# A change to a kernel

A Trainium2 kernel in raw Bass. Each change is traced through the code before it is run; then its result is given, and at the end why.

## The inputs

From the reference program:

~~~python
kernel_name = 'mk_cond_seq_d1_seqx_r2_b22e02'
~~~

The reference program's inputs, by name, type and shape:

~~~text
x: float32 [2, 2048, 576]
cond_1152: float32 [2, 576]
L0_cond_W_qkv: float32 [576, 1728]
L0_cond_b_qkv: float32 [1728]
L0_cond_W_proj: float32 [576, 576]
L0_cond_b_proj: float32 [576]
L0_cond_W_fc1: float32 [576, 2304]
L0_cond_b_fc1: float32 [2304]
L0_cond_W_fc2: float32 [2304, 576]
L0_cond_b_fc2: float32 [576]
L0_cond_W_ada: float32 [576, 3456]
L0_cond_b_ada: float32 [3456]
~~~

## The kernel

This version passes the check below. Parts that the changes do not touch are left out, as marked.

~~~python
from contextlib import ExitStack
import numpy as np
import concourse.bass as bass
from concourse import mybir
F = mybir.dt.float32
R = mybir.dt.float32r
ALU = mybir.AluOpType
ACT = mybir.ActivationFunctionType
AX = mybir.AxisListType
B = 2
L = 2048
C = 576
H = 16
D = 36
FF = 2304
T = B * L
EPS = 1e-6
SCALE = float(D) ** -0.5
CH = 512
NCH = T // CH
KT = 5
NF = 2 * C // 128
HALF = C // 2
VW = 64 + D + 1
SPLIT = (0, 1, 2, 3, 4, 5, 6, 8, 9, 10, 11, 12, 13, 14)
ON_POOL = (1, 4, 6, 9, 11, 13)
class Counter:
    def __init__(self, sem):
        self.sem = sem
        self.n = 0
    def now(self):
        return (self, self.n)
class Queues:
    def __init__(self):
        self.q = {e: [] for e in ("sync", "tensor", "vector", "scalar", "gpsimd")}
    def put(self, eng, fn, waits=(), inc=None, by=1):
        if inc is not None:
            inc.n += by
        self.q[eng].append(([w for w in waits if w is not None], fn, inc, by))
        return inc.now() if inc is not None else None
    def run(self, eng, e):
        seen = {}
        for waits, fn, inc, by in self.q[eng]:
            for c, v in waits:
                if v > 0 and seen.get(c, 0) < v:
                    e.wait_ge(c.sem, v)
                    seen[c] = v
            ins = fn(e)
            if inc is not None:
                ins.then_inc(inc.sem, by)
    def emit(self, nc):
        with nc.Block() as block:
            for name in self.q:
                def body(e, name=name):
                    self.run(name, e)
                blocks = {"sync": block.sync, "tensor": block.tensor, "vector": block.vector,
                                "scalar": block.scalar, "gpsimd": block.gpsimd}
                blocks[name](body)
class Scope:
    def __init__(self, nc, ctx, tag, sems):
        self.nc, self.ctx, self.tag, self.sems = nc, ctx, tag, sems
    def sb(self, name, shape, dt=F):
        return self.ctx.enter_context(self.nc.sbuf_tensor(f"{self.tag}_{name}", shape, dt))
    def ps(self, name, shape):
        return self.ctx.enter_context(self.nc.psum_tensor(f"{self.tag}_{name}", shape, F))
    def sem(self, name):
        return Counter(self.sems.enter_context(self.nc.semaphore(f"{self.tag}_s_{name}")))
def drain(q, counters):
    for c in counters:
        q.q["sync"].append(([c.now()], lambda e: None, None, 0))
def finish(q):
    out = q.q["sync"]
    while out and out[-1][2] is None:
        out.pop()
def split_rows(q, s, W, wh, wl, wm, wr, c0, nc_, stg, s_ld, s_hi, s_lo, s_z, free):
    toks = []
    z = q.put("vector", lambda e: e.memset(wr[64:128, :].bitcast(F), 0.0), (), s_z)
    for kt in range(KT):
        b = kt % 2
        w = stg[b]
        if kt < 4:
            ld = q.put("sync", lambda e, kt=kt, w=w: e.dma_start(w[:, 0:nc_], W[kt * 128:kt * 128 + 128, c0:c0 + nc_]),
                       (free[b],), s_ld[b], 16)
            hi = q.put("scalar", lambda e, kt=kt, w=w: e.activation(wh[:, kt, :], w[:, 0:nc_], ACT.Copy), (ld,), s_hi)
            lo = q.put("vector", lambda e, kt=kt, w=w: e.tensor_tensor(
                wl[:, kt, :], w[:, 0:nc_], wh[:, kt, :].bitcast(F), ALU.subtract), (ld, hi), s_lo)
        else:
            q.put("sync", lambda e, w=w: e.dma_start(w[0:64, 0:nc_], W[512:576, c0:c0 + nc_]), (free[b],), s_ld[b], 16)
            ld = q.put("sync", lambda e, w=w: e.dma_start(w[64:128, 0:nc_], W[512:576, c0:c0 + nc_]), (free[b],),
                       s_ld[b], 16)
            hi = q.put("scalar", lambda e, w=w: e.activation(wm[:, :], w[:, 0:nc_], ACT.Copy), (ld,), s_hi)
            lo = q.put("vector", lambda e, w=w: e.tensor_tensor(
                wr[0:64, :], w[0:64, 0:nc_], wm[0:64, :].bitcast(F), ALU.subtract), (ld, hi), s_lo)
        free[b] = lo
        toks += [lo, hi]
    return [toks[-2], toks[-1], z]
def passes(wh, wl, wm, wr, hh, lo, wsl, tsl):
    out = []
    for kt in range(4):
        out += [(wh[:, kt, wsl], hh[:, kt, tsl]), (wh[:, kt, wsl], lo[:, kt, tsl]), (wl[:, kt, wsl], hh[:, kt, tsl])]
    out += [(wm[:, wsl], hh[:, 4, tsl]), (wr[:, wsl], hh[:, 4, tsl])]
    return out
def passes_t(wh, wl, wm, wr, hh, lo, wsl, tsl):
    out = []
    for kt in range(4):
        out += [(hh[:, kt, tsl], wh[:, kt, wsl]), (hh[:, kt, tsl], wl[:, kt, wsl]), (lo[:, kt, tsl], wh[:, kt, wsl])]
    out += [(hh[:, 4, tsl], wm[:, wsl]), (hh[:, 4, tsl], wr[:, wsl])]
    return out
def program(nc, x, cond, W_qkv, b_qkv, W_proj, b_proj, W_fc1, b_fc1, W_fc2, b_fc2, W_ada, b_ada, out):
    xf = x.rearrange("b l c -> (b l) c")
    of = out.rearrange("b l c -> (b l) c")
    def dram(name, shape):
        return nc.dram_tensor(name, shape, F, kind="Internal").ap()
    qkh = dram("qkh", [2 * C, T])
    qkl = dram("qkl", [2 * C, T])
    vd = dram("vd", [T, H * (D + 1)])
# ... lines 117 to 121 left out
    gd = dram("gd", [2, 2, C])
    with ExitStack() as top:
        P = Scope(nc, top, "g", top)
        ident = P.sb("ident", [128, 128])
# ... lines 126 to 132 left out
        with ExitStack() as ctx:
            A = Scope(nc, ctx, "a", top)
# ... lines 135 to 147 left out
def phase_setup(nc, P, ident, adaT, eps, bq, sc, ks0, wh, wl, wm, wr, cond, W_ada, b_ada, W_qkv, b_qkv):
    with ExitStack() as ctx:
        S = Scope(nc, ctx, "s", P.sems)
# ... lines 151 to 160 left out
        s_c, s_b, s_bq = S.sem("c"), S.sem("b"), S.sem("bq")
# ... lines 162 to 179 left out
        for kt in range(KT):
# ... lines 181 to 192 left out
        for kt in range(KT):
# ... lines 194 to 214 left out
        q.emit(nc)
def phase_qkv(nc, A, ident, adaT, eps, bq, sc, qs0, ks0, mx, gd, wh, wl, wm, wr, xf, W_ada, b_ada, b_qkv, qkh, qkl,
              vd):
    q = Queues()
# ... lines 219 to 226 left out
    xn = A.sb("xn", [128, 4, 640])
    st = A.sb("st", [128, 4, 2, 6])
    mv = A.sb("mv", [128, 4, 2])
    sd = A.sb("sd", [128, 4])
    rs = A.sb("rs", [128, 4])
    hf = [A.sb(f"hf{i}", [128, CH]) for i in range(2)]
    hh = [A.sb(f"hh{i}", [128, KT, CH], R) for i in range(2)]
    lo = [A.sb(f"lo{i}", [128, 4, CH], R) for i in range(2)]
    tf = [A.sb(f"tf{i}", [128, CH]) for i in range(2)]
    th = [A.sb(f"th{i}", [128, CH], R) for i in range(2)]
# ... lines 237 to 239 left out
    pt = [A.ps(f"pt{i}", [128, 512]) for i in range(2)]
    pm = [A.ps(f"pm{i}", [128, 512]) for i in range(4)]
    s_x = [A.sem(f"x{i}") for i in range(2)]
    s_bv, s_st, s_sd, s_rs, s_xn = A.sem("bv"), A.sem("st"), A.sem("sd"), A.sem("rs"), A.sem("xn")
    s_tp, s_hf, s_hh, s_lo = A.sem("tp"), A.sem("hf"), A.sem("hh"), A.sem("lo")
# ... lines 245 to 251 left out
    free = {"x": [None, None], "xn": None, "pt": [None, None], "hf": [None, None], "h": [None, None],
            "pm": [None] * 4, "tf": [None, None], "tl": [None, None], "vc": [None, None], "rs": None}
    ready = {}
    n_pt = [0]
    n_pm = [0]
    def load(c):
        i = c % 2
        return q.put("sync", lambda e: e.dma_start(
            xin[i][:, :, :], xf[c * CH:(c + 1) * CH, :].rearrange("(t p) c -> p t c", p=128)), (free["x"][i],),
            s_x[i], 16)
# ... lines 262 to 271 left out
        trs = q.put("vector", lambda e: e.reciprocal(rs[:, :], sd[:, :]), (tsd,), s_rs)
# ... lines 273 to 283 left out
        for kt in range(KT):
# ... lines 285 to 348 left out
        for dst, src, r in ((qs0, qkh, 0), (qs0, qkl, 36), (qs0, qkh, 72), (ks0, qkh, 0), (ks0, qkh, 36),
                            (ks0, qkl, 72)):
# ... lines 351 to 353 left out
        for _ in range(5):
# ... lines 355 to 365 left out
    for _ in prepare(0):
# ... lines 367 to 369 left out
        nxt = prepare(c + 1) if c + 1 < NCH else iter(())
# ... lines 371 to 423 left out
        for _ in nxt:
            pass
    for _ in top0:
# ... lines 427 to 429 left out
def phase_attention(nc, A, ident, qs0, ks0, mx, qkh, qkl, vd, aod):
    q = Queues()
    NB = 3
    NH = B * H
    qs = [qs0] + [A.sb(f"qs{i}", [128, L], R) for i in range(1, NB)]
    ks = [ks0] + [A.sb(f"ks{i}", [128, L], R) for i in range(1, NB)]
    vf = [A.sb(f"vf{i}", [128, 16, VW]) for i in range(2)]
    vs = [A.sb(f"vs{i}", [128, 16, VW], R) for i in range(2)]
    NP = 7
    NR = 6
    pt = [A.sb(f"pt{i}", [128, 1024]) for i in range(NP)]
    ph = [A.sb(f"ph{i}", [128, 1024], R) for i in range(NR)]
    pl = [A.sb(f"pl{i}", [128, 1024], R) for i in range(NR)]
    oa = A.sb("oa", [D + 1, 1024])
    ob = A.sb("ob", [D + 1, 1024])
# ... lines 445 to 449 left out
    ml = A.sb("ml", [16, 128], R)
    st = [A.ps(f"st{i}", [128, 1024]) for i in range(2)]
    op = A.ps("op", [128, 1024])
    sp = [A.ps(f"sp{i}", [128, 512]) for i in range(2)]
    s_qk = [A.sem(f"qk{i}") for i in range(NB)]
    s_v = [A.sem(f"v{i}") for i in range(2)]
    s_m = [A.sem(f"m{i}") for i in range(NB)]
    s_ao = [A.sem(f"ao{i}") for i in range(2)]
    s_ini, s_vs, s_s, s_mx, s_nm, s_mt, s_mh = (A.sem("ini"), A.sem("vs"), A.sem("s"), A.sem("mx"), A.sem("nm"),
                                                A.sem("mt"), A.sem("mh"))
    s_plg = A.sem("plg")
    s_st, s_p, s_ph, s_pl, s_pv = A.sem("st"), A.sem("p"), A.sem("ph"), A.sem("pl"), A.sem("pv")
    s_oe, s_oc, s_ot, s_rc, s_an = A.sem("oe"), A.sem("oc"), A.sem("ot"), A.sem("rc"), A.sem("an")
    for i in range(1, NB):
        q.put("vector", lambda e, i=i: e.memset(ks[i][96:128, :].bitcast(F), 1.0), (), s_ini)
    for i in range(2):
        q.put("vector", lambda e, i=i: e.memset(vf[i][:, :, :], 0.0), (), s_ini)
        q.put("vector", lambda e, i=i: e.memset(vs[i][:, :, :].bitcast(F), 0.0), (), s_ini)
    ini = s_ini.now()
    free = {"qk": [None] * NB, "v": [None, None], "vs": [None, None], "st": [None, None], "pt": [None] * NP,
            "ph": [None] * NR, "sp": [None, None], "op": None, "mx": None, "nm": None, "mh": None,
            "oa": None, "oc": None, "rc": None, "ao": [None, None]}
    tqk, tv, tvs, tm_ = {}, {}, {}, {}
    n_sp, n_ph = [0], [0]
    def load(h):
        i, b, hd = h % NB, h // H, h % H
        sl = slice(b * L, (b + 1) * L)
        for dst, src, r in ((qs, qkh, 0), (qs, qkl, 36), (qs, qkh, 72), (ks, qkh, 0), (ks, qkh, 36), (ks, qkl, 72)):
            f0 = hd * D + (C if dst is ks else 0)
            tqk[h] = q.put("sync", lambda e, dst=dst, src=src, r=r, f0=f0: e.dma_start(
                dst[i][r:r + D, :].bitcast(F), src[f0:f0 + D, sl]), (ini, free["qk"][i]), s_qk[i], 16)
    def load_v(h):
        b, hd, v = h // H, h % H, h % 2
        sl = slice(b * L, (b + 1) * L)
        tv[h] = q.put("sync", lambda e: e.dma_start(
            vf[v][:, :, 0:D + 1],
            vd[sl, hd * (D + 1):(hd + 1) * (D + 1)].rearrange("(k p) d -> p k d", p=128)), (ini, free["v"][v]),
            s_v[v], 16)
    def split_v(h):
        v = h % 2
        t = q.put("vector", lambda e: e.tensor_copy(vs[v][:, :, 0:D + 1], vf[v][:, :, 0:D + 1]),
                  (ini, tv[h], free["v"][v]), s_vs)
        tvs[h] = q.put("vector", lambda e: e.tensor_tensor(
            vs[v][:, :, 64:VW], vf[v][:, :, 0:D + 1], vs[v][:, :, 0:D + 1].bitcast(F), ALU.subtract), (t,), s_vs)
    def slot():
        j = n_sp[0] % 2
        n_sp[0] += 1
        return j
    def score_max(h, n):
        qb, k4 = n // 4, n % 4
        i, j = h % NB, slot()
        t = q.put("tensor", lambda e: e.matmul(
            sp[j][:, :], qs[i][0:108, qb * 128:qb * 128 + 128], ks[i][0:108, k4 * 512:k4 * 512 + 512], start=True,
            stop=True), (tqk[h], free["sp"][j]), s_s)
        free["sp"][j] = q.put("vector", lambda e: e.tensor_reduce(mx[:, qb, k4:k4 + 1], sp[j][:, :], AX.X, ALU.max),
                              (t, free["mx"]), s_mx)
    def row_max(h):
        t = q.put("vector", lambda e: e.tensor_reduce(nm[:, :], mx[:, :, :], AX.X, ALU.max, negate=True),
                  (s_mx.now(), free["nm"]), s_nm)
        free["mx"] = t
        return t
    def max_rows(h, t):
        i, j = h % NB, slot()
        t = q.put("tensor", lambda e: e.transpose(sp[j][0:16, 0:128], nm[:, :], ident[:, :]), (t, free["sp"][j]), s_mt)
        free["nm"] = t
        t1 = q.put("vector", lambda e: e.tensor_copy(mh[:, :], sp[j][0:16, 0:128]), (t, free["mh"]), s_mh)
        t2 = q.put("vector", lambda e: e.tensor_tensor(ml[:, :], sp[j][0:16, 0:128], mh[:, :].bitcast(F),
                                                       ALU.subtract), (t1, free["mh"]), s_mh)
        free["sp"][j] = t2
        q.put("sync", lambda e: e.dma_start(qs[i][108:109, :].bitcast(F), mh[:, :].bitcast(F)),
              (t1,), s_m[i], 16)
        tm_[h] = q.put("sync", lambda e: e.dma_start(qs[i][109:110, :].bitcast(F), ml[:, :].bitcast(F)), (t2,),
                       s_m[i], 16)
        free["mh"] = tm_[h]
    pend = {}
    def scores_t(g):
        h, u, kb = g // 32, (g // 16) % 2, g % 16
        i, j = h % NB, g % 2
        for a in range(2):
            t = q.put("tensor", lambda e, a=a: e.matmul(
                st[j][:, a * 512:a * 512 + 512], ks[i][0:110, kb * 128:kb * 128 + 128],
                qs[i][0:110, u * 1024 + a * 512:u * 1024 + a * 512 + 512], start=True, stop=True),
                (ini, tqk[h], tm_[h], free["st"][j]), s_st if a else None)
        return t
    def exps(g, t):
        j, p = g % 2, g % NP
        tp = q.put("scalar", lambda e: e.activation(pt[p][:, :], st[j][:, :], ACT.Exp, scale=SCALE),
                   (t, free["pt"][p]), s_p)
        free["st"][j] = tp
        pend[g] = (None, tp, tp)
    def high(g):
        p, tp = g % NP, pend[g][1]
        r = n_ph[0] % NR
        n_ph[0] += 1
        th = q.put("scalar", lambda e: e.activation(ph[r][:, :], pt[p][:, :], ACT.Copy), (tp, free["ph"][r]), s_ph)
        pend[g] = (r, th, None)
    def low(g):
        p = g % NP
        r, th, _ = pend[g]
        pool = g % 16 in ON_POOL
        tl = q.put("gpsimd" if pool else "vector", lambda e: e.tensor_tensor(
            pl[r][:, :], pt[p][:, :], ph[r][:, :].bitcast(F), ALU.subtract), (th, free["ph"][r]),
            s_plg if pool else s_pl)
        free["pt"][p] = tl
        pend[g] = (r, th, tl)
    def pv(g):
        h, kb = g // 32, g % 16
        v, p = h % 2, g % NP
        r, t0, t1 = pend.pop(g)
        first, last = kb == 0, kb == 15
        if r is None:
            parts = [(vf[v][:, kb, :], pt[p], t0)]
        else:
            parts = [(vs[v][:, kb, :], ph[r], t0), (vs[v][:, kb, :], pl[r], t1)]
        for n, (w, m, tk) in enumerate(parts):
            for a in range(2):
                t = q.put("tensor", lambda e, w=w, m=m, a=a, n=n: e.matmul(
                    op[0:VW, a * 512:a * 512 + 512], w, m[:, a * 512:a * 512 + 512],
                    start=first and n == 0, stop=last and n == len(parts) - 1),
                    (tk, tvs[h], free["op"] if first else None), s_pv)
                if n == len(parts) - 1 and a == 1:
                    if r is None:
                        free["pt"][p] = t
                    else:
                        free["ph"][r] = t
                    if last and (g // 16) % 2 == 1:
                        free["v"][v] = t
                yield t
    def o_out(g, t):
        free["op_src"] = t
        q.put("scalar", lambda e: e.activation(oa[:, :], op[64:VW, :], ACT.Copy), (t, free["oa"]), s_oe)
        t = q.put("scalar", lambda e: e.activation(ob[:, :], op[0:D + 1, :], ACT.Copy), (t, free["oa"]), s_oe)
        free["op"] = t
        t = q.put("gpsimd", lambda e: e.tensor_tensor(oc[:, :], oa[:, :], ob[:, :], ALU.add), (t, free["oc"]), s_oc)
        free["oa"] = t
        return t
    def o_norm(g, t):
        h, u = g // 32, (g // 16) % 2
        b, hd = h // H, h % H
        j, k = slot(), (g // 16) % 2
        for n in range(8):
            tt = q.put("tensor", lambda e, n=n: e.transpose(sp[j][:, n * 37:n * 37 + 37], oc[:, n * 128:n * 128 + 128],
                                                            ident[0:37, 0:37]), (t, free["sp"][j]), s_ot)
        free["oc"] = tt
        view = sp[j][:, 0:296].rearrange("p (n d) -> p n d", d=37)
        t1 = q.put("vector", lambda e: e.reciprocal(rc[:, :], view[:, :, D]), (tt, free["rc"]), s_rc)
        t2 = q.put("vector", lambda e: e.tensor_tensor(
            ao[k][:, :, :], view[:, :, 0:D], rc[:, :].unsqueeze(2).to_broadcast([128, 8, D]), ALU.mult),
            (t1, free["ao"][k]), s_an)
        free["sp"][j] = t2
        free["rc"] = t2
        r0 = b * L + u * 1024
        free["ao"][k] = q.put("sync", lambda e: e.dma_start(
            aod[r0:r0 + 1024, hd * D:(hd + 1) * D].rearrange("(n p) d -> p n d", p=128), ao[k][:, :, :]), (t2,),
            s_ao[k], 16)
    tqk[0] = None
    late = row_max(0)
    load(1)
    load_v(0)
    max_rows(0, late)
    split_v(0)
    G = NH * 32
    LAG = 4
    LEAD = 6
    todo = [64]
    def maxima(n, upto):
        while n > 0 and todo[0] < min(upto, NH * 64):
            h, k = divmod(todo[0], 64)
            score_max(h, k)
            todo[0] += 1
            n -= 1
            if k == 63:
                rows.append((h, row_max(h)))
    rows = []
    maxima(2 * LEAD, 64 + 2 * LEAD)
    done = {}
    for g in range(G + LAG + 4):
        h, s = g // 32, g % 32
        upto = 2 * (g + 1) + 64 + 2 * LEAD
        late = rows.pop() if rows else None
        if g < G:
            if s == 0 and h + 2 < NH:
                load(h + 2)
            if h + 1 < NH and s == LAG + 1:
                load_v(h + 1)
            t = scores_t(g)
            exps(g, t)
            if s == 31:
                free["qk"][h % NB] = t
        if 0 <= g - 1 < G and (g - 1) % 16 in SPLIT:
            high(g - 1)
        maxima(1, upto)
        tl = None
        now = []
        if 0 <= g - LAG < G and (g - LAG) % 16 == 1:
            now.append(g - LAG - 1)
        if 0 <= g - LAG < G and (g - LAG) % 16:
            now.append(g - LAG)
        for k in now:
            for n, tl in enumerate(pv(k)):
                if n == 0:
                    maxima(1, upto)
        maxima(1, upto)
        if late is not None:
            max_rows(*late)
        if g in done:
            o_norm(*done.pop(g))
        if 0 <= g - 2 < G and (g - 2) % 16 in SPLIT:
            low(g - 2)
        if tl is not None and (g - LAG) % 16 == 15:
            done[g + 3] = (g - LAG, o_out(g - LAG, tl))
        if g < G and h + 1 < NH and s == 16:
            split_v(h + 1)
    drain(q, s_ao + s_m + s_qk + s_v)
    q.emit(nc)
def phase_proj(nc, A, ident, adaT, eps, gd, xf, aod, W_proj, b_proj, b_fc2, hth, htl, y1):
    q = Queues()
    wh = A.sb("wh", [128, 4, C], R)
    wl = A.sb("wl", [128, 4, C], R)
    wm = A.sb("wm", [128, C], R)
    wr = A.sb("wr", [128, C], R)
    stg = [A.sb(f"stg{i}", [128, C]) for i in range(2)]
    gt = A.sb("gt", [128, 2, 2, C])
    bb = A.sb("bb", [128, 2, C])
    gb = A.sb("gb", [128, 2, 2, C])
    ai = [A.sb(f"ai{i}", [128, 4, 640]) for i in range(2)]
    xi = [A.sb(f"xi{i}", [128, 4, C]) for i in range(2)]
    x1 = [A.sb(f"x1{i}", [128, 4, C]) for i in range(2)]
    xo = A.sb("xo", [128, 4, C])
    ug = [A.sb(f"ug{i}", [128, HALF]) for i in range(2)]
    xn = A.sb("xn", [128, 4, 640])
    st = A.sb("st", [128, 4, 2, 6])
    mv = A.sb("mv", [128, 4, 2])
    sd = A.sb("sd", [128, 4])
    rs = A.sb("rs", [128, 4])
    ah = [A.sb(f"ah{i}", [128, KT, CH], R) for i in range(2)]
    al = [A.sb(f"al{i}", [128, 4, CH], R) for i in range(2)]
    hf = [A.sb(f"hf{i}", [128, CH]) for i in range(2)]
    hh = A.sb("hh", [128, KT, CH], R)
    hl = A.sb("hl", [128, 4, CH], R)
    pt = [A.ps(f"pt{i}", [128, 512]) for i in range(4)]
    pm = [A.ps(f"pm{i}", [128, 512]) for i in range(4)]
    s_w = [A.sem(f"w{i}") for i in range(2)]
    s_whi, s_wlo, s_z, s_bc, s_gb = A.sem("whi"), A.sem("wlo"), A.sem("z"), A.sem("bc"), A.sem("gb")
    s_a = [A.sem(f"a{i}") for i in range(2)]
    s_x = [A.sem(f"x{i}") for i in range(2)]
    s_tp, s_ah, s_al, s_mm, s_ug, s_xg, s_x1 = (A.sem("tp"), A.sem("ah"), A.sem("al"), A.sem("mm"), A.sem("ug"),
                                                A.sem("xg"), A.sem("xa"))
    s_st, s_sd, s_rs, s_xn, s_xo, s_hf, s_hh, s_hl = (A.sem("st"), A.sem("sd"), A.sem("rs"), A.sem("xn"), A.sem("xo"),
                                                      A.sem("hf"), A.sem("hh"), A.sem("hl"))
    s_y, s_ho = A.sem("y"), A.sem("ho")
    tw = split_rows(q, A, W_proj, wh, wl, wm, wr, 0, C, stg, s_w, s_whi, s_wlo, s_z, [None, None])
    for g in range(2):
        for b in range(2):
            q.put("sync", lambda e, g=g, b=b: e.dma_start(gt[:, g, b, :], gd[g, b, :].partition_broadcast(128)), (),
                  s_bc, 16)
    for g, src in enumerate((b_proj, b_fc2)):
        tbc = q.put("sync", lambda e, g=g, src=src: e.dma_start(bb[:, g, :], src.partition_broadcast(128)), (),
                    s_bc, 16)
    for g in range(2):
        for b in range(2):
            tgb = q.put("gpsimd", lambda e, g=g, b=b: e.tensor_tensor(gb[:, g, b, :], gt[:, g, b, :], bb[:, g, :],
                                                                      ALU.mult), (tbc,), s_gb)
    free = {"ai": [None, None], "xi": [None, None], "pt": [None] * 4, "pm": [None] * 4, "ah": [None, None], "ug": [None, None],
            "x1": [None, None], "xo": None, "xn": None, "rs": None, "hf": [None, None], "hh": None}
    n_pt, n_pm, n_ug = [0], [0], [0]
    tx1 = {}
    ta_, txg_, tah_ = {}, {}, {}
    def load(c):
        i = c % 2
        rows = slice(c * CH, (c + 1) * CH)
        q.put("sync", lambda e: e.dma_start(ai[i][:, :, 0:C], aod[rows, :].rearrange("(t p) c -> p t c", p=128)),
              (free["ai"][i],), s_a[i], 16)
        ta_[c] = q.put("sync", lambda e: e.dma_start(
            ai[i][:, :, C:640], aod[rows, 512:C].rearrange("(t p) c -> p t c", p=128)), (free["ai"][i],), s_a[i], 16)
        tx = q.put("sync", lambda e: e.dma_start(xi[i][:, :, :], xf[rows, :].rearrange("(t p) c -> p t c", p=128)),
                   (free["xi"][i],), s_x[i], 16)
        for t in range(4):
            txg_[c] = q.put("gpsimd", lambda e, t=t: e.tensor_tensor(
                xi[i][:, t, :], xi[i][:, t, :], gb[:, 0, c // (NCH // 2), :], ALU.add), (tx, tgb), s_xg)
    def turn(c):
        i = c % 2
        for kt in range(KT):
            j = n_pt[0] % 4
            n_pt[0] += 1
            for t in range(4):
                ttp = q.put("tensor", lambda e, t=t, kt=kt, j=j: e.transpose(
                    pt[j][:, t * 128:t * 128 + 128], ai[i][:, t, kt * 128:kt * 128 + 128], ident[:, :]),
                    (ta_[c], free["pt"][j]), s_tp)
            tah = q.put("scalar", lambda e, kt=kt, j=j: e.activation(ah[i][:, kt, :], pt[j][:, :], ACT.Copy),
                        (ttp, free["ah"][i]), s_ah)
            if kt < 4:
                tal = q.put("vector", lambda e, kt=kt, j=j: e.tensor_tensor(
                    al[i][:, kt, :], pt[j][:, :], ah[i][:, kt, :].bitcast(F), ALU.subtract), (tah, free["ah"][i]),
                    s_al)
            else:
                tal = q.put("vector", lambda e, kt=kt, j=j: e.tensor_tensor(
                    ah[i][64:128, kt, :], pt[j][64:128, :], ah[i][64:128, kt, :].bitcast(F), ALU.subtract), (tah,),
                    s_al)
            free["pt"][j] = tal
            if kt == KT - 1:
                free["ai"][i] = ttp
                tah_[c] = [tah, tal]
            yield
    def project(c):
        i, b = c % 2, c // (NCH // 2)
        for t in range(4):
            for n2 in range(2):
                m, k = n_pm[0] % 4, n_ug[0] % 2
                n_pm[0] += 1
                n_ug[0] += 1
                cs = slice(n2 * HALF, (n2 + 1) * HALF)
                for n, (w, a) in enumerate(passes_t(wh, wl, wm, wr, ah[i], al[i], cs, slice(t * 128, t * 128 + 128))):
                    tm = q.put("tensor", lambda e, w=w, a=a, n=n, m=m: e.matmul(
                        pm[m][:, 0:HALF], w, a, start=n == 0, stop=n == 13),
                        tw + tah_[c] + [free["pm"][m]], s_mm if n == 13 else None)
                tu = q.put("vector", lambda e, m=m, k=k, cs=cs: e.tensor_tensor(
                    ug[k][:, :], pm[m][:, 0:HALF], gt[:, 0, b, cs], ALU.mult), (tm, tbc, free["ug"][k]), s_ug)
                free["pm"][m] = tu
                t1 = q.put("gpsimd", lambda e, t=t, k=k, cs=cs: e.tensor_tensor(
                    x1[i][:, t, cs], ug[k][:, :], xi[i][:, t, cs], ALU.add), (tu, txg_[c], free["x1"][i]), s_x1)
                free["ug"][k] = t1
                if t == 3 and n2 == 1:
                    free["ah"][i] = tm
                    free["xi"][i] = t1
                    tx1[c] = t1
                yield
    def second(c):
        i, b = c % 2, c // (NCH // 2)
        rows = slice(c * CH, (c + 1) * CH)
        for t in range(4):
            for g in range(2):
                ts = q.put("vector", lambda e, t=t, g=g: e.bn_stats(
                    st[:, t, g, :], x1[i][:, t, g * HALF:(g + 1) * HALF]), (tx1[c], free["rs"]), s_st)
            ts = q.put("vector", lambda e, t=t: e.bn_aggr(mv[:, t, :], st[:, t, :, :]), (ts, free["xn"]), s_st)
        yield
        tsd = q.put("scalar", lambda e: e.activation(sd[:, :], mv[:, :, 1], ACT.Sqrt, bias=eps[:, 0:1]), (ts,), s_sd)
        trs = q.put("vector", lambda e: e.reciprocal(rs[:, :], sd[:, :]), (tsd,), s_rs)
        free["rs"] = trs
        yield
        for t in range(4):
            for a, z, d in ((0, C, 0), (512, C, C)):
                txn = q.put("vector", lambda e, t=t, a=a, z=z, d=d: e.tensor_scalar(
                    xn[:, t, d:d + z - a], x1[i][:, t, a:z], mv[:, t, 0:1], rs[:, t:t + 1], ALU.subtract, ALU.mult),
                    (trs, free["xn"]), s_xn)
            txo = q.put("gpsimd", lambda e, t=t: e.tensor_tensor(xo[:, t, :], x1[i][:, t, :], gb[:, 1, b, :], ALU.add),
                        (tx1[c], tgb, free["xo"]), s_xo)
            yield
        free["x1"][i] = txn
        free["xo"] = q.put("scalar", lambda e: e.dma_start(y1[rows, :].rearrange("(t p) c -> p t c", p=128),
                                                         xo[:, :, :]), (txo,), s_y, 16)
        for kt in range(KT):
            j, k = n_pt[0] % 4, kt % 2
            n_pt[0] += 1
            for t in range(4):
                ttp = q.put("tensor", lambda e, t=t, kt=kt, j=j: e.transpose(
                    pt[j][:, t * 128:t * 128 + 128], xn[:, t, kt * 128:kt * 128 + 128], ident[:, :]),
                    (txn, free["pt"][j]), s_tp)
            thf = q.put("scalar", lambda e, kt=kt, j=j, k=k: e.activation(
                hf[k][:, :], pt[j][:, :], ACT.Identity, bias=adaT[:, 3, kt, b:b + 1], scale=adaT[:, 4, kt, b:b + 1]),
                (ttp, free["hf"][k]), s_hf)
            free["pt"][j] = thf
            thh = q.put("scalar", lambda e, kt=kt, k=k: e.activation(hh[:, kt, :], hf[k][:, :], ACT.Copy),
                        (thf, free["hh"]), s_hh)
            if kt < 4:
                thl = q.put("vector", lambda e, kt=kt, k=k: e.tensor_tensor(
                    hl[:, kt, :], hf[k][:, :], hh[:, kt, :].bitcast(F), ALU.subtract), (thh, free["hh"]), s_hl)
            else:
                thl = q.put("vector", lambda e, kt=kt, k=k: e.tensor_tensor(
                    hh[64:128, kt, :], hf[k][64:128, :], hh[64:128, kt, :].bitcast(F), ALU.subtract), (thh,), s_hl)
            free["hf"][k] = thl
            yield
        free["xn"] = ttp
        q.put("scalar", lambda e: e.dma_start(hth[:, :, rows].rearrange("k p t -> p k t"), hh[:, :, :].bitcast(F)),
              (thh, thl), s_ho, 16)
        free["hh"] = q.put("scalar", lambda e: e.dma_start(htl[:, :, rows].rearrange("k p t -> p k t"),
                                                         hl[:, :, :].bitcast(F)), (thl,), s_ho, 16)
    load(0)
    for _ in turn(0):
        pass
    for c in range(NCH + 1):
        if c + 1 < NCH:
            load(c + 1)
        main = project(c) if c < NCH else iter(())
        nxt = turn(c + 1) if c + 1 < NCH else iter(())
        prev = second(c - 1) if c > 0 else iter(())
        for _ in range(2):
            next(prev, None)
        for _ in main:
            next(nxt, None)
            next(prev, None)
            next(prev, None)
        for _ in nxt:
            pass
        for _ in prev:
            pass
    drain(q, s_w + s_a + s_x + [s_bc, s_y, s_ho])
    q.emit(nc)
def phase_mlp(nc, A, gd, hth, htl, y1, y2, of, W_fc1, b_fc1, W_fc2):
    NT = FF // 2 // 128
    FH = FF // 2
    q = Queues()
# ... lines 852 to 857 left out
    stg = [A.sb(f"stg{i}", [128, C]) for i in range(4)]
    b1 = A.sb("b1", [128, FF // 128])
    gt = A.sb("gt", [128, 2, C])
    hh = [A.sb(f"hh{i}", [128, KT, CH], R) for i in range(2)]
    hl = [A.sb(f"hl{i}", [128, 4, CH], R) for i in range(2)]
    af = [A.sb(f"af{i}", [128, CH]) for i in range(2)]
    ah = A.sb("ah", [128, NT, CH], R)
    al = A.sb("al", [128, NT, CH], R)
    yi = [A.sb(f"yi{i}", [128, C]) for i in range(2)]
    ug = [A.sb(f"ug{i}", [128, HALF]) for i in range(2)]
    pf = [A.ps(f"pf{i}", [128, 512]) for i in range(4)]
    pm = [A.ps(f"pm{i}", [128, 512]) for i in range(4)]
    s_w = [A.sem(f"w{i}") for i in range(4)]
    s_whi, s_wlo, s_z, s_c = A.sem("whi"), A.sem("wlo"), A.sem("z"), A.sem("c")
    s_h = [A.sem(f"h{i}") for i in range(2)]
    s_yi = [A.sem(f"yi{i}") for i in range(2)]
    s_yo = [A.sem(f"yo{i}") for i in range(2)]
    s_f1, s_af, s_ah, s_al, s_f2, s_ug, s_y = (A.sem("f1"), A.sem("af"), A.sem("ah"), A.sem("al"), A.sem("f2"),
                                               A.sem("ug"), A.sem("y"))
    for b in range(2):
        q.put("sync", lambda e, b=b: e.dma_start(gt[:, b, :], gd[1, b, :].partition_broadcast(128)), (), s_c, 16)
    tc = q.put("sync", lambda e: e.dma_start(b1[:, :], b_fc1.rearrange("(f p) -> p f", p=128),
                                             allow_slow_non_contiguous=True), (), s_c, 16)
    free = {"h": [None, None], "pf": [None] * 4, "pm": [None] * 4, "af": [None, None], "a": None,
            "yi": [None, None], "ug": [None, None]}
    th = {}
    n_pf, n_pm, n_ug, n_y = [0], [0], [0], [0]
    stfree = [None] * 4
    n_st = [0]
# ... lines 887 to 889 left out
    wrote = {}
    def load(n):
        i, c = n % 2, n % NCH
        rows = slice(c * CH, (c + 1) * CH)
        q.put("sync", lambda e: e.dma_start(hh[i][:, :, :].bitcast(F), hth[:, :, rows].rearrange("k p t -> p k t")),
              (free["h"][i],), s_h[i], 16)
        th[n] = q.put("sync", lambda e: e.dma_start(hl[i][:, :, :].bitcast(F),
                                                    htl[:, :, rows].rearrange("k p t -> p k t")),
                      (free["h"][i],), s_h[i], 16)
    def pair(src, r0, rows, c0, cols, hi_out, lo_out, wfree):
        i = n_st[0] % 4
        n_st[0] += 1
        for r in range(0, 128, rows):
            ld = q.put("sync", lambda e, r=r: e.dma_start(stg[i][r:r + rows, 0:cols],
                                                          src[r0:r0 + rows, c0:c0 + cols]), (stfree[i],), s_w[i], 16)
        hi = q.put("scalar", lambda e: e.activation(hi_out, stg[i][:, 0:cols], ACT.Copy), (ld, wfree), s_whi)
        lo = q.put("vector", lambda e: e.tensor_tensor(
            lo_out, stg[i][0:rows, 0:cols], hi_out[0:rows].bitcast(F), ALU.subtract), (ld, hi, wfree), s_wlo)
        stfree[i] = lo
        return [hi, lo]
    tz = q.put("vector", lambda e: e.memset(wr[64:128, :].bitcast(F), 0.0), (), s_z)
    def weights1(half, wfree):
        for g in range(3):
            cs = slice(g * G3, (g + 1) * G3)
            for kt in range(4):
                t = pair(W_fc1, kt * 128, 128, half * FH + g * G3, G3, wh[:, kt, cs], wl[:, kt, cs], wfree)
                yield
            tw1[g] = pair(W_fc1, 512, 64, half * FH + g * G3, G3, wm[:, cs], wr[0:64, cs], wfree) + [tz]
            yield
    def weights2(half, wfree):
        for k in range(NT):
            tw2[k] = pair(W_fc2, half * FH + k * 128, 128, 0, C, vh[:, k, :], vl[:, k, :], wfree)
            yield
    load(0)
    for n in range(2 * NCH):
        half, c = n // NCH, n % NCH
        i, b = n % 2, c // (NCH // 2)
        gen1 = gen2 = iter(())
        if n == 0:
            for _ in weights1(0, None):
                pass
        if c == 0:
            gen2 = weights2(half, s_f2.now() if half else None)
        if n + 1 < 2 * NCH:
            load(n + 1)
        for f in range(NT):
            m, j = n_pf[0] % 4, n_pf[0] % 2
            n_pf[0] += 1
            for k, (w, a) in enumerate(passes(wh, wl, wm, wr, hh[i], hl[i], slice(f * 128, f * 128 + 128),
                                              slice(0, CH))):
                tm = q.put("tensor", lambda e, w=w, a=a, k=k, m=m: e.matmul(
                    pf[m][:, :], w, a, start=k == 0, stop=k == 13),
                    tw1[f // 3] + [th[n], free["pf"][m]], s_f1 if k == 13 else None)
            ta = q.put("scalar", lambda e, f=f, j=j, m=m, half=half: e.activation(
                af[j][:, :], pf[m][:, :], ACT.Gelu_apprx_tanh, bias=b1[:, half * NT + f:half * NT + f + 1]),
                (tm, tc, free["af"][j]), s_af)
            free["pf"][m] = ta
            tah = q.put("vector", lambda e, f=f, j=j: e.tensor_copy(ah[:, f, :], af[j][:, :]), (ta, free["a"]), s_ah)
# ... lines 948 to 955 left out
        dst = y2 if half == 0 else of
        src = y1 if half == 0 else y2
# ... lines 958 to 990 left out
_INS = ["x", "cond_1152", "L0_cond_W_qkv", "L0_cond_b_qkv", "L0_cond_W_proj", "L0_cond_b_proj", "L0_cond_W_fc1",
        "L0_cond_b_fc1", "L0_cond_W_fc2", "L0_cond_b_fc2", "L0_cond_W_ada", "L0_cond_b_ada"]
def kernel(**inputs):
# ... lines 994 to 997 left out
    for name in _INS:
        a = np.ascontiguousarray(inputs[name])
        arrays[f"in_{name}"] = a
        args.append(nc.dram_tensor(f"in_{name}", a.shape, mybir.dt.from_np(a.dtype), kind="ExternalInput").ap())
    args.append(nc.dram_tensor("out_0", (B, L, C), F, kind="ExternalOutput").ap())
# ... lines 1003 to 1006 left out
~~~

## The check

Each version is built for the chip and then run in the instruction-level simulator with its race detector on. The run must end, and the outputs must be finite and agree with the reference within bounds. A version can fail by a data race, a semaphore race, a deadlock, NaN or inf, wrong values, a read of memory that it has not written, or a refusal by the build. The simulator fills memory that was never written with NaN and refuses most reads of bytes that still belong to an earlier tile.

## Change 1, to the kernel above

~~~diff
--- before.py
+++ after.py
@@ -24,6 +24,7 @@
 VW = 64 + D + 1
 SPLIT = (0, 1, 2, 3, 4, 5, 6, 8, 9, 10, 11, 12, 13, 14)
 ON_POOL = (1, 4, 6, 9, 11, 13)
+LAST = (1, 3, 5, 8, 10, 12, 14)
 class Counter:
     def __init__(self, sem):
         self.sem = sem
@@ -455,17 +456,19 @@
     s_v = [A.sem(f"v{i}") for i in range(2)]
     s_m = [A.sem(f"m{i}") for i in range(NB)]
     s_ao = [A.sem(f"ao{i}") for i in range(2)]
+    s_one = [A.sem(f"one{i}") for i in range(NB)]
     s_ini, s_vs, s_s, s_mx, s_nm, s_mt, s_mh = (A.sem("ini"), A.sem("vs"), A.sem("s"), A.sem("mx"), A.sem("nm"),
                                                 A.sem("mt"), A.sem("mh"))
-    s_plg = A.sem("plg")
+    s_plg, s_phd = A.sem("plg"), A.sem("phd")
     s_st, s_p, s_ph, s_pl, s_pv = A.sem("st"), A.sem("p"), A.sem("ph"), A.sem("pl"), A.sem("pv")
     s_oe, s_oc, s_ot, s_rc, s_an = A.sem("oe"), A.sem("oc"), A.sem("ot"), A.sem("rc"), A.sem("an")
-    for i in range(1, NB):
-        q.put("vector", lambda e, i=i: e.memset(ks[i][96:128, :].bitcast(F), 1.0), (), s_ini)
-    for i in range(2):
-        q.put("vector", lambda e, i=i: e.memset(vf[i][:, :, :], 0.0), (), s_ini)
-        q.put("vector", lambda e, i=i: e.memset(vs[i][:, :, :].bitcast(F), 0.0), (), s_ini)
-    ini = s_ini.now()
+    one = [None] * NB
+    zero = [None, None]
+    def ones(eng, i, after):
+        one[i] = q.put(eng, lambda e: e.memset(ks[i][96:128, :].bitcast(F), 1.0), (after,), s_one[i])
+    def zeros(i, after):
+        q.put("gpsimd", lambda e: e.memset(vf[i][:, :, :], 0.0), (after,), s_ini)
+        zero[i] = q.put("gpsimd", lambda e: e.memset(vs[i][:, :, :].bitcast(F), 0.0), (), s_ini)
     free = {"qk": [None] * NB, "v": [None, None], "vs": [None, None], "st": [None, None], "pt": [None] * NP,
             "ph": [None] * NR, "sp": [None, None], "op": None, "mx": None, "nm": None, "mh": None,
             "oa": None, "oc": None, "rc": None, "ao": [None, None]}
@@ -477,18 +480,18 @@
         for dst, src, r in ((qs, qkh, 0), (qs, qkl, 36), (qs, qkh, 72), (ks, qkh, 0), (ks, qkh, 36), (ks, qkl, 72)):
             f0 = hd * D + (C if dst is ks else 0)
             tqk[h] = q.put("sync", lambda e, dst=dst, src=src, r=r, f0=f0: e.dma_start(
-                dst[i][r:r + D, :].bitcast(F), src[f0:f0 + D, sl]), (ini, free["qk"][i]), s_qk[i], 16)
+                dst[i][r:r + D, :].bitcast(F), src[f0:f0 + D, sl]), (one[i], free["qk"][i]), s_qk[i], 16)
     def load_v(h):
         b, hd, v = h // H, h % H, h % 2
         sl = slice(b * L, (b + 1) * L)
         tv[h] = q.put("sync", lambda e: e.dma_start(
             vf[v][:, :, 0:D + 1],
-            vd[sl, hd * (D + 1):(hd + 1) * (D + 1)].rearrange("(k p) d -> p k d", p=128)), (ini, free["v"][v]),
+            vd[sl, hd * (D + 1):(hd + 1) * (D + 1)].rearrange("(k p) d -> p k d", p=128)), (zero[v], free["v"][v]),
             s_v[v], 16)
     def split_v(h):
         v = h % 2
         t = q.put("vector", lambda e: e.tensor_copy(vs[v][:, :, 0:D + 1], vf[v][:, :, 0:D + 1]),
-                  (ini, tv[h], free["v"][v]), s_vs)
+                  (zero[v], tv[h], free["v"][v]), s_vs)
         tvs[h] = q.put("vector", lambda e: e.tensor_tensor(
             vs[v][:, :, 64:VW], vf[v][:, :, 0:D + 1], vs[v][:, :, 0:D + 1].bitcast(F), ALU.subtract), (t,), s_vs)
     def slot():
@@ -529,7 +532,7 @@
             t = q.put("tensor", lambda e, a=a: e.matmul(
                 st[j][:, a * 512:a * 512 + 512], ks[i][0:110, kb * 128:kb * 128 + 128],
                 qs[i][0:110, u * 1024 + a * 512:u * 1024 + a * 512 + 512], start=True, stop=True),
-                (ini, tqk[h], tm_[h], free["st"][j]), s_st if a else None)
+                (one[i], tqk[h], tm_[h], free["st"][j]), s_st if a else None)
         return t
     def exps(g, t):
         j, p = g % 2, g % NP
@@ -539,6 +542,12 @@
         pend[g] = (None, tp, tp)
     def high(g):
         p, tp = g % NP, pend[g][1]
+        if g >= G - 32 and g % 16 in LAST:
+            r = n_ph[0] % NR
+            n_ph[0] += 1
+            th = q.put("vector", lambda e: e.tensor_copy(ph[r][:, :], pt[p][:, :]), (tp, free["ph"][r]), s_phd)
+            pend[g] = (r, th, None)
+            return
         r = n_ph[0] % NR
         n_ph[0] += 1
         th = q.put("scalar", lambda e: e.activation(ph[r][:, :], pt[p][:, :], ACT.Copy), (tp, free["ph"][r]), s_ph)
@@ -604,16 +613,20 @@
             s_ao[k], 16)
     tqk[0] = None
     late = row_max(0)
+    ones("vector", 1, None)
+    zeros(0, None)
+    ones("gpsimd", 2, zero[0])
+    zeros(1, one[2])
+    max_rows(0, late)
     load(1)
     load_v(0)
-    max_rows(0, late)
     split_v(0)
     G = NH * 32
     LAG = 4
     LEAD = 6
     todo = [64]
-    def maxima(n, upto):
-        while n > 0 and todo[0] < min(upto, NH * 64):
+    def maxima(g, n, upto):
+        while g > 0 and n > 0 and todo[0] < min(upto, NH * 64):
             h, k = divmod(todo[0], 64)
             score_max(h, k)
             todo[0] += 1
@@ -621,7 +634,6 @@
             if k == 63:
                 rows.append((h, row_max(h)))
     rows = []
-    maxima(2 * LEAD, 64 + 2 * LEAD)
     done = {}
     for g in range(G + LAG + 4):
         h, s = g // 32, g % 32
@@ -634,11 +646,11 @@
                 load_v(h + 1)
             t = scores_t(g)
             exps(g, t)
-            if s == 31:
+            if g % 32 == 31:
                 free["qk"][h % NB] = t
         if 0 <= g - 1 < G and (g - 1) % 16 in SPLIT:
             high(g - 1)
-        maxima(1, upto)
+        maxima(g, 1, upto)
         tl = None
         now = []
         if 0 <= g - LAG < G and (g - LAG) % 16 == 1:
@@ -648,8 +660,8 @@
         for k in now:
             for n, tl in enumerate(pv(k)):
                 if n == 0:
-                    maxima(1, upto)
-        maxima(1, upto)
+                    maxima(g, 1, upto)
+        maxima(g, 1, upto)
         if late is not None:
             max_rows(*late)
         if g in done:
@@ -669,7 +681,7 @@
     wm = A.sb("wm", [128, C], R)
     wr = A.sb("wr", [128, C], R)
     stg = [A.sb(f"stg{i}", [128, C]) for i in range(2)]
-    gt = A.sb("gt", [128, 2, 2, C])
+    gt = A.sb("gt", [128, 2, C])
     bb = A.sb("bb", [128, 2, C])
     gb = A.sb("gb", [128, 2, 2, C])
     ai = [A.sb(f"ai{i}", [128, 4, 640]) for i in range(2)]
@@ -677,7 +689,7 @@
     x1 = [A.sb(f"x1{i}", [128, 4, C]) for i in range(2)]
     xo = A.sb("xo", [128, 4, C])
     ug = [A.sb(f"ug{i}", [128, HALF]) for i in range(2)]
-    xn = A.sb("xn", [128, 4, 640])
+    xn = [A.sb(f"xn{i}", [128, 4, 640]) for i in range(2)]
     st = A.sb("st", [128, 4, 2, 6])
     mv = A.sb("mv", [128, 4, 2])
     sd = A.sb("sd", [128, 4])
@@ -701,20 +713,22 @@
     tw = split_rows(q, A, W_proj, wh, wl, wm, wr, 0, C, stg, s_w, s_whi, s_wlo, s_z, [None, None])
     for g in range(2):
         for b in range(2):
-            q.put("sync", lambda e, g=g, b=b: e.dma_start(gt[:, g, b, :], gd[g, b, :].partition_broadcast(128)), (),
+            dst = gb[:, 1, b, :] if g else gt[:, b, :]
+            q.put("sync", lambda e, g=g, b=b, dst=dst: e.dma_start(dst, gd[g, b, :].partition_broadcast(128)), (),
                   s_bc, 16)
     for g, src in enumerate((b_proj, b_fc2)):
         tbc = q.put("sync", lambda e, g=g, src=src: e.dma_start(bb[:, g, :], src.partition_broadcast(128)), (),
                     s_bc, 16)
     for g in range(2):
         for b in range(2):
-            tgb = q.put("gpsimd", lambda e, g=g, b=b: e.tensor_tensor(gb[:, g, b, :], gt[:, g, b, :], bb[:, g, :],
-                                                                      ALU.mult), (tbc,), s_gb)
+            gate = gb[:, 1, b, :] if g else gt[:, b, :]
+            tgb = q.put("gpsimd", lambda e, g=g, b=b, gate=gate: e.tensor_tensor(
+                gb[:, g, b, :], gate, bb[:, g, :], ALU.mult), (tbc,), s_gb)
     free = {"ai": [None, None], "xi": [None, None], "pt": [None] * 4, "pm": [None] * 4, "ah": [None, None], "ug": [None, None],
-            "x1": [None, None], "xo": None, "xn": None, "rs": None, "hf": [None, None], "hh": None}
+            "x1": [None, None], "xo": None, "xn": [None, None], "mv": None, "rs": None, "hf": [None, None], "hh": None}
     n_pt, n_pm, n_ug = [0], [0], [0]
     tx1 = {}
-    ta_, txg_, tah_ = {}, {}, {}
+    ta_, txg_, tah_, txn_ = {}, {}, {}, {}
     def load(c):
         i = c % 2
         rows = slice(c * CH, (c + 1) * CH)
@@ -722,6 +736,9 @@
               (free["ai"][i],), s_a[i], 16)
         ta_[c] = q.put("sync", lambda e: e.dma_start(
             ai[i][:, :, C:640], aod[rows, 512:C].rearrange("(t p) c -> p t c", p=128)), (free["ai"][i],), s_a[i], 16)
+    def load_x(c):
+        i = c % 2
+        rows = slice(c * CH, (c + 1) * CH)
         tx = q.put("sync", lambda e: e.dma_start(xi[i][:, :, :], xf[rows, :].rearrange("(t p) c -> p t c", p=128)),
                    (free["xi"][i],), s_x[i], 16)
         for t in range(4):
@@ -764,7 +781,7 @@
                         pm[m][:, 0:HALF], w, a, start=n == 0, stop=n == 13),
                         tw + tah_[c] + [free["pm"][m]], s_mm if n == 13 else None)
                 tu = q.put("vector", lambda e, m=m, k=k, cs=cs: e.tensor_tensor(
-                    ug[k][:, :], pm[m][:, 0:HALF], gt[:, 0, b, cs], ALU.mult), (tm, tbc, free["ug"][k]), s_ug)
+                    ug[k][:, :], pm[m][:, 0:HALF], gt[:, b, cs], ALU.mult), (tm, tbc, free["ug"][k]), s_ug)
                 free["pm"][m] = tu
                 t1 = q.put("gpsimd", lambda e, t=t, k=k, cs=cs: e.tensor_tensor(
                     x1[i][:, t, cs], ug[k][:, :], xi[i][:, t, cs], ALU.add), (tu, txg_[c], free["x1"][i]), s_x1)
@@ -774,14 +791,14 @@
                     free["xi"][i] = t1
                     tx1[c] = t1
                 yield
-    def second(c):
+    def norm(c):
         i, b = c % 2, c // (NCH // 2)
         rows = slice(c * CH, (c + 1) * CH)
         for t in range(4):
             for g in range(2):
                 ts = q.put("vector", lambda e, t=t, g=g: e.bn_stats(
                     st[:, t, g, :], x1[i][:, t, g * HALF:(g + 1) * HALF]), (tx1[c], free["rs"]), s_st)
-            ts = q.put("vector", lambda e, t=t: e.bn_aggr(mv[:, t, :], st[:, t, :, :]), (ts, free["xn"]), s_st)
+            ts = q.put("vector", lambda e, t=t: e.bn_aggr(mv[:, t, :], st[:, t, :, :]), (ts, free["mv"]), s_st)
         yield
         tsd = q.put("scalar", lambda e: e.activation(sd[:, :], mv[:, :, 1], ACT.Sqrt, bias=eps[:, 0:1]), (ts,), s_sd)
         trs = q.put("vector", lambda e: e.reciprocal(rs[:, :], sd[:, :]), (tsd,), s_rs)
@@ -790,21 +807,25 @@
         for t in range(4):
             for a, z, d in ((0, C, 0), (512, C, C)):
                 txn = q.put("vector", lambda e, t=t, a=a, z=z, d=d: e.tensor_scalar(
-                    xn[:, t, d:d + z - a], x1[i][:, t, a:z], mv[:, t, 0:1], rs[:, t:t + 1], ALU.subtract, ALU.mult),
-                    (trs, free["xn"]), s_xn)
+                    xn[i][:, t, d:d + z - a], x1[i][:, t, a:z], mv[:, t, 0:1], rs[:, t:t + 1], ALU.subtract, ALU.mult),
+                    (trs, free["xn"][i]), s_xn)
             txo = q.put("gpsimd", lambda e, t=t: e.tensor_tensor(xo[:, t, :], x1[i][:, t, :], gb[:, 1, b, :], ALU.add),
                         (tx1[c], tgb, free["xo"]), s_xo)
             yield
-        free["x1"][i] = txn
+        free["x1"][i] = free["mv"] = txn_[c] = txn
         free["xo"] = q.put("scalar", lambda e: e.dma_start(y1[rows, :].rearrange("(t p) c -> p t c", p=128),
                                                          xo[:, :, :]), (txo,), s_y, 16)
+        yield
+    def turn2(c):
+        i, b = c % 2, c // (NCH // 2)
+        rows = slice(c * CH, (c + 1) * CH)
         for kt in range(KT):
             j, k = n_pt[0] % 4, kt % 2
             n_pt[0] += 1
             for t in range(4):
                 ttp = q.put("tensor", lambda e, t=t, kt=kt, j=j: e.transpose(
-                    pt[j][:, t * 128:t * 128 + 128], xn[:, t, kt * 128:kt * 128 + 128], ident[:, :]),
-                    (txn, free["pt"][j]), s_tp)
+                    pt[j][:, t * 128:t * 128 + 128], xn[i][:, t, kt * 128:kt * 128 + 128], ident[:, :]),
+                    (txn_[c], free["pt"][j]), s_tp)
             thf = q.put("scalar", lambda e, kt=kt, j=j, k=k: e.activation(
                 hf[k][:, :], pt[j][:, :], ACT.Identity, bias=adaT[:, 3, kt, b:b + 1], scale=adaT[:, 4, kt, b:b + 1]),
                 (ttp, free["hf"][k]), s_hf)
@@ -819,30 +840,32 @@
                     hh[64:128, kt, :], hf[k][64:128, :], hh[64:128, kt, :].bitcast(F), ALU.subtract), (thh,), s_hl)
             free["hf"][k] = thl
             yield
-        free["xn"] = ttp
+        free["xn"][i] = ttp
         q.put("scalar", lambda e: e.dma_start(hth[:, :, rows].rearrange("k p t -> p k t"), hh[:, :, :].bitcast(F)),
               (thh, thl), s_ho, 16)
         free["hh"] = q.put("scalar", lambda e: e.dma_start(htl[:, :, rows].rearrange("k p t -> p k t"),
                                                          hl[:, :, :].bitcast(F)), (thl,), s_ho, 16)
     load(0)
+    load_x(0)
+    load(1)
     for _ in turn(0):
         pass
-    for c in range(NCH + 1):
+    for c in range(NCH + 2):
         if c + 1 < NCH:
-            load(c + 1)
+            load_x(c + 1)
+        if c + 2 < NCH:
+            load(c + 2)
         main = project(c) if c < NCH else iter(())
         nxt = turn(c + 1) if c + 1 < NCH else iter(())
-        prev = second(c - 1) if c > 0 else iter(())
-        for _ in range(2):
-            next(prev, None)
+        prev = norm(c - 1) if 0 < c <= NCH else iter(())
+        old = turn2(c - 2) if c > 1 else iter(())
         for _ in main:
             next(nxt, None)
             next(prev, None)
-            next(prev, None)
-        for _ in nxt:
-            pass
-        for _ in prev:
-            pass
+            next(old, None)
+        for g in (nxt, prev, old):
+            for _ in g:
+                pass
     drain(q, s_w + s_a + s_x + [s_bc, s_y, s_ho])
     q.emit(nc)
 def phase_mlp(nc, A, gd, hth, htl, y1, y2, of, W_fc1, b_fc1, W_fc2):
@@ -874,10 +897,6 @@
     s_yo = [A.sem(f"yo{i}") for i in range(2)]
     s_f1, s_af, s_ah, s_al, s_f2, s_ug, s_y = (A.sem("f1"), A.sem("af"), A.sem("ah"), A.sem("al"), A.sem("f2"),
                                                A.sem("ug"), A.sem("y"))
-    for b in range(2):
-        q.put("sync", lambda e, b=b: e.dma_start(gt[:, b, :], gd[1, b, :].partition_broadcast(128)), (), s_c, 16)
-    tc = q.put("sync", lambda e: e.dma_start(b1[:, :], b_fc1.rearrange("(f p) -> p f", p=128),
-                                             allow_slow_non_contiguous=True), (), s_c, 16)
     free = {"h": [None, None], "pf": [None] * 4, "pm": [None] * 4, "af": [None, None], "a": None,
             "yi": [None, None], "ug": [None, None]}
     th = {}
@@ -920,13 +939,21 @@
         for k in range(NT):
             tw2[k] = pair(W_fc2, half * FH + k * 128, 128, 0, C, vh[:, k, :], vl[:, k, :], wfree)
             yield
-    load(0)
+    first = weights1(0, None)
+    for k in range(5):
+        next(first)
+        if k == 2:
+            load(0)
+    for b in range(2):
+        q.put("sync", lambda e, b=b: e.dma_start(gt[:, b, :], gd[1, b, :].partition_broadcast(128)), (), s_c, 16)
+    tc = q.put("sync", lambda e: e.dma_start(b1[:, :], b_fc1.rearrange("(f p) -> p f", p=128),
+                                             allow_slow_non_contiguous=True), (), s_c, 16)
     for n in range(2 * NCH):
         half, c = n // NCH, n % NCH
         i, b = n % 2, c // (NCH // 2)
         gen1 = gen2 = iter(())
         if n == 0:
-            for _ in weights1(0, None):
+            for _ in first:
                 pass
         if c == 0:
             gen2 = weights2(half, s_f2.now() if half else None)
~~~

### Trace

1. The diff in order.
   - `LAST` is a new constant.
   - Attention: new semaphores `s_one[0..2]` and `s_phd`. The memsets of `ks[1]`, `ks[2]`, `vf`, `vs` become `ones` and `zeros`, mostly on gpsimd, and `ini` is replaced by `one[i]` and `zero[v]`.
   - `high` gains a vector branch for the last head.
   - `max_rows(0, late)` moves before `load(1)`. The initial twelve maxima go, and `maxima` takes `g` and does nothing at g=0.
   - `s == 31` becomes `g % 32 == 31`, the same value.
   - Proj: `gt` shrinks to [128,2,C] and the gate for g=1 is loaded into `gb[:,1]`. `xn` gets two buffers. `load` splits off `load_x`, `second` splits into `norm` and `turn2`, and the loop runs NCH+2 trips.
   - MLP: five weight pairs are queued early, with `load(0)` after the third. The `gt` and `b1` loads follow.

2. Memsets, `ks`. Can a load land before the ones? `ones("vector", 1, None)` and `ones("gpsimd", 2, zero[0])` both run before any load of that slot. `load(1)` is emitted after the first, and `load(2)` at g=0 after the second. Each load waits `one[i]`, value 1 on its own semaphore, so the overlap of rows 72:108 with 96:128 is ordered. Slot 0 has `one[0]=None`. The old code also memset only `range(1, NB)`, so `ks0` gets its ones outside this phase and nothing here removes them. Closed by `(one[i], free["qk"][i])`.

3. Memsets, `vf` and `vs`. `s_ini` now has gpsimd as its only incrementer: `vf0`=1, `vs0`=2, `vf1`=3, `vs1`=4, so `zero[0]`=2 and `zero[1]`=4. Could the wait for 2 be met by later increments? `ones(2)` waits `zero[0]`, and `zeros(1, one[2])` waits for that, so increments 3 and 4 start only after 2. The Trainium skill's warning that Pool instructions are no barrier between cores concerns one reading what another core wrote. These memsets read nothing and write separate buffers. `load_v(1)` at g=5 waits 4, and `split_v(1)` at s=16 waits `zero[1]` and `tv[1]`. `pv` reads the zero pad columns behind `tvs[h]`, whose chain contains the zero wait. Both targets are SBUF, legal for gpsimd. Of what the removed `ini` wait covered, `scores_t` reads only `ks`, and `one[i]` replaces it.

4. `max_rows(0, late)` first. It uses slot 0, `nm`, `ident` and `qs0`, and waits `late`. Its sync DMAs wait on vector tokens whose producers stand ahead of anything needing `load(1)`. Vector order is row_max(0), ones(1), the two `mh`/`ml` ops, then `split_v(0)`. No backward wait appears.

5. Maxima schedule. Is `tm_[1]` present when `scores_t(32)` is built?
   - Trips 1 to 4 do 2 each, total 8. Trip 5 has pv(0) and pv(1), so 4, total 12. Trips 6 onward do 3 each: 27 after g=10, 42 after g=15, 45 after g=16.
   - The cap is 2(g+1)+12: 34, 44, 46. At g=17 both are 48, and afterwards the cap governs.
   - It reaches 64 at g=25, so k=63 appends to `rows`. At g=26 `late` pops and `max_rows(1)` fills `tm_[1]`, six trips before g=32.
   - At g=20, where `(g-LAG)%16==0`, there are two calls, enough for a cap rising by 2. Later heads follow the cap as before.
   - The first `score_max(2)` comes at g=26, with `tqk[2]` set at g=0. The one for head 3 starts at g=57, after `load(3)` at g=32.

6. Vector `high`. `G - 32` = 992, and `G` is assigned before the first call. All `LAST` members are in `SPLIT`. The copy waits `tp` (pt written) and `free["ph"][r]` (the matmuls six splits ago). For split 6, r was last used by split 0, whose pv is emitted at trip 5 and the copy at trip 7, so the token is already there. `low` waits `th`, including on gpsimd for 1, 14-type mixes such as 8 (vector) and 1 (pool). `free["pt"]=tl` therefore covers the read by the copy. `s_phd` has one incrementer. fp32 to float32r by `tensor_copy` is the form already used for `mh`. Correction to the wording above: index 14 is not in `ON_POOL`, so its `low` is on vector; the wait is the same.

7. Proj gates. `gb[:,1,b]` receives a DMA, then `gate * bb` is written in place. `tbc` is the sixth transfer, value 96, the full total on `s_bc`, so every gate and bias has landed. `norm` reads `gb[:,1]` behind `tgb`; `project` reads `gt[:, b, cs]` behind `tbc`. In and out are the same elements, so no partial overlap.

8. Proj loads. At trip c, `load(c+2)` writes `ai[c%2]`. Is `free["ai"]` from `turn(c)`? `turn(0)` finished before the loop, and `turn(c)` is exhausted at the end of trip c-1, so yes. The transposes waited the full `s_a` value, so successive loads do not share an in-flight count. `load_x(c+1)` waits `free["xi"]` from `project(c-1)`. Its gpsimd adds stand after those adds in the queue, so no cycle. Indices stop at 7.

9. `norm` and `turn2`. `norm` yields 7 times and `turn2` 5, inside 8 steps of `main`, then all are exhausted.
   - Trip 2: project(2), norm(1), turn(3), turn2(0). Trip 3: norm(2) writes `xn[0]` and waits `free["xn"][0]`, set by turn2(0) in trip 2. `turn2(1)` reads `xn[1]` with `txn_[1]` from trip 2.
   - Last trips: c=8 runs norm(7) and turn2(6); c=9 runs turn2(7).
   - `mv` formerly waited on `free["xn"]`. It now waits `free["mv"]`=txn, the last reader of `mv` and `rs`. The scalar read of `mv` precedes it through `tsd` and `trs`.
   - `x1[i]` is released by `txn`, while the `txo` reader is gpsimd, as is the next writer. The first `t1` of the next `project` on that buffer waits `tu`, which waited `free["ug"][0]`, a `t1` queued on gpsimd behind the four `txo`, so the write comes after the reads.
   - `hh` and `hl` keep `free["hh"]`; both DMAs on `s_ho` are counted.

10. Space in proj. Growth is 10240-4608=5632 bytes. The printed buffers sum: weights 23040, stg 4608, gt 4608, bb 4608, gb 9216, ai 20480, xi 18432, x1 18432, xo 9216, ug 2304, xn 20480, small 256, ah 20480, al 16384, hf 4096, hh 10240, hl 8192 = 195072. The skill's usable figure is about 208 KiB. The scopes of `qs0` and `ks0` in `program` are left out; even both live (16384) leave about 1,400 for the globals. This stays a small residue. PSUM is unchanged at 8 banks.

11. MLP. `next(first)` five times gives four pairs and the group-0 tail, so `tw1[0]` is set; the rest come at n=0. `tz` is queued earlier, `load(0)` sets `th[0]`, and `tc` is full at 48 before its use. The fifth pair waits `stfree[0]`, already emitted. The remaining uses of `gt` are left out.

12. Weighing. Every token refers to an instruction emitted earlier, so no wait cycle arises. The riskiest new access is `norm` writing `xn[i]` while `turn2` reads the other buffer; `(trs, free["xn"][i])` closes it. Proj space with unseen globals is the main remaining doubt. A pass is expected.

Verdict before the run: it passes the check (chance of passing: 87 in 100).

### Result

The version passed the check.

## Why change 1 passed

A near version failed with a data race:

~~~text
RaceCondition: Serialization hazard (Pool instruction with Q7 core 6 writing SBUF partitions 96-111 then Pool instruction with Q7 core 0 writing SBUF partitions 96-111): the earlier instruction is Pool instruction #9 and engine Pool is only synchronized with Pool instructions through #7 when the current instruction issues; two Q7 cores both reading, or both writing, the same 16 SBUF partitions at the same time can corrupt data and hang the Pool engine (seen on trn2 hardware). Make the Pool engine wait for the earlier instruction's completion before it issues the current one.
Earlier instruction:
[cut]
~~~

From that version to this one:

~~~diff
--- before.py
+++ after.py
@@ -465,8 +465,8 @@
     one = [None] * NB
     zero = [None, None]
-    def ones(eng, i):
-        one[i] = q.put(eng, lambda e: e.memset(ks[i][96:128, :].bitcast(F), 1.0), (), s_one[i])
-    def zeros(i):
-        q.put("gpsimd", lambda e: e.memset(vf[i][:, :, :], 0.0), (), s_ini)
+    def ones(eng, i, after):
+        one[i] = q.put(eng, lambda e: e.memset(ks[i][96:128, :].bitcast(F), 1.0), (after,), s_one[i])
+    def zeros(i, after):
+        q.put("gpsimd", lambda e: e.memset(vf[i][:, :, :], 0.0), (after,), s_ini)
         zero[i] = q.put("gpsimd", lambda e: e.memset(vs[i][:, :, :].bitcast(F), 0.0), (), s_ini)
     free = {"qk": [None] * NB, "v": [None, None], "vs": [None, None], "st": [None, None], "pt": [None] * NP,
@@ -614,8 +614,8 @@
     tqk[0] = None
     late = row_max(0)
-    ones("vector", 1)
-    zeros(0)
-    ones("gpsimd", 2)
-    zeros(1)
+    ones("vector", 1, None)
+    zeros(0, None)
+    ones("gpsimd", 2, zero[0])
+    zeros(1, one[2])
     max_rows(0, late)
     load(1)
~~~

The easiest break is the Pool memset order at the start of attention. `ones("gpsimd", 2, zero[0])` writes `ks[2][96:128]`. By the settled rule, a Pool compute instruction counts its cores from the operand's start partition, so core 0 writes 96-111 there. The `vf` and `vs` memsets start at partition 0, so their core 6 writes 96-111. The buffers differ, but the partitions are the same.

The near version queued `zeros(0)`, `ones("gpsimd", 2)`, `zeros(1)` with no waits. Its message names core 6 then core 0 on 96-111, with the earlier instruction #9 and Pool synchronized only through #7. The pair is likely the `vs[0]` memset and the `ks[2]` memset; the cut message does not print it.

Here `(after,)` with `zero[0]` holds the `ks[2]` memset until the `vs[0]` memset has completed. `zeros(1, one[2])` holds the `vf[1]` memset in the opposite case, core 0 then core 6; removing that wait alone was not run. The `vs[1]` memset needs no wait of its own, since it follows the `vf[1]` memset, which already waited. The kernel before the change ran all of these memsets on `"vector"`, so no Q7 core took part. The rule comes from the message, which reports the hazard on trn2 hardware.

The trace in hindsight. The forecast was right, but step 3 set the real risk aside with a wrong reason. It did trace both waits, only to order the `s_ini` counts. False steps:
- Step 3: "write separate buffers" was taken as enough. Both kinds of memset write partitions 96-111, through core 6 and core 0, and that needs the waits.
- Step 5: "The one for head 3 starts at g=57". At 57 the cap is 128, which ends head 2; head 3 starts at g=58, still after `load(3)` at g=32.
- Step 12: "The riskiest new access is `norm` writing `xn[i]`". It is the `ks[2]` memset on Pool.

Steps 2, 10 and 11 touch left-out lines; the pass settles that proj fits and, in the simulator, that those uses hold.

To carry over. When memsets move to Pool, compare the start partitions of neighbouring Pool instructions: if different Q7 cores write the same 16 partitions, even in different buffers, look for a wait on the earlier one's completion.
